# A change to a kernel

A Trainium2 kernel in raw Bass. Each change is traced through the code before it is run; then its result is given, and at the end why.

## The inputs

From the reference program:

~~~python
kernel_name = 'mk_lm_tower_d2_tok_ids2048_r4_48239a'
~~~

The reference program's inputs, by name, type and shape:

~~~text
x: int32 [8, 256]
L0_tok_Wq: float32 [4, 512, 128]
L0_tok_Wk: float32 [4, 512, 128]
L0_attn_Wr: float32 [2048, 512]
L0_attn_Wk: float32 [2048, 512]
L0_attn_Wv: float32 [2048, 512]
L0_attn_Wo: float32 [512, 2048]
L0_attn_time_decay: float32 [16, 128]
L0_attn_time_first: float32 [16, 128]
L0_attn_time_mix_k: float32 [1, 1, 512]
L0_attn_time_mix_v: float32 [1, 1, 512]
L0_attn_time_mix_r: float32 [1, 1, 512]
L0_ffn_w1: float32 [2048, 512]
L0_ffn_b1: float32 [2048]
L0_ffn_w2: float32 [512, 2048]
L0_ffn_b2: float32 [512]
L1_attn_Wq: float32 [512, 2048]
L1_attn_Wk: float32 [512, 2048]
L1_attn_Wv: float32 [512, 2048]
L1_attn_Wo: float32 [2048, 512]
L1_ffn_lut: float32 [16]
L1_ffn_gate_idx: int32 [1376, 512]
L1_ffn_up_idx: int32 [1376, 512]
L1_ffn_down_idx: int32 [512, 1376]
~~~

## The kernel

This version passes the check below. Parts that the changes do not touch are left out, as marked.

~~~python
from contextlib import ExitStack
import concourse.bass as bass
from concourse import mybir
ALU = mybir.AluOpType
ACT = mybir.ActivationFunctionType
AX = mybir.AxisListType
F32 = mybir.dt.float32
F16 = mybir.dt.float16
BF16 = mybir.dt.bfloat16
I32 = mybir.dt.int32
I16 = mybir.dt.int16
P = 128
B, S, D = 8, 256, 512
# ... lines 14 to 29 left out
M_GROUPS = HEADS // 4
# ... lines 31 to 54 left out
def build(nc, a):
    with ExitStack() as ctx:
# ... lines 57 to 80 left out
        ps = ctx.enter_context(nc.psum_tensor("ps", [P, 8, 512], F32))
# ... lines 82 to 124 left out
        prob_hi, prob_lo, pT_in = (sem(x) for x in (
            "prob_hi", "prob_lo", "pT_in"))
# ... lines 127 to 152 left out
        mv_ps, mv_hi, mv_lo, mo_ps, mo_hi, mo_lo, mw_ps, mw_acc = (sem(x) for x in (
            "mv_ps", "mv_hi", "mv_lo", "mo_ps", "mo_hi", "mo_lo", "mw_ps", "mw_acc"))
# ... lines 155 to 158 left out
        te, ve, se, ge = nc.tensor, nc.vector, nc.scalar, nc.gpsimd
# ... lines 160 to 170 left out
        def pe_project(u, bank, done, w, x, between=None):
            for kt in range(KT):
                if kt == 1 and between is not None:
                    between()
                for n, (i, j) in enumerate(PASSES):
                    mm = te.matmul(ps[:, bank, :], w(i, kt), x(j, kt), start=(kt == 0 and n == 0),
                                   stop=(kt == KT - 1 and n == 2))
            mm.then_inc(done, 1)
        def pe_scores(pe, u):
            pe.wait_ge(q_split, u + 1)
            pe.wait_ge(k_split, u + 1)
            for b in range(2):
                t0 = b * S
                first = ps[:, 2, b * P:b * P + P]
                second = ps[:, 3, b * S:b * S + S]
                for n, (i, j) in enumerate(PASSES):
                    te.matmul(first, qs[i][:, t0:t0 + P], ks[j][:, t0:t0 + P], start=(n == 0), stop=(n == 2))
                for n, (i, j) in enumerate(PASSES):
                    mm = te.matmul(second, qs[i][:, t0 + P:t0 + S], ks[j][:, t0:t0 + S], start=(n == 0), stop=(n == 2))
            mm.then_inc(scored, 1)
        def pe_transpose_probs(pe, u):
            pe.wait_ge(probs, u + 1)
            for b in range(2):
                for i in range(3):
                    at = b * 384 + i * P
                    mm = te.transpose(ps[:, 4 + b, i * P:i * P + P], prob[:, at:at + P], ident[:, :])
            mm.then_inc(pT_ps, 1)
        def act_q(act, u):
            act.wait_ge(q_ps, u + 1)
            se.activation(qs[0], ps[:, 0, :], ACT.Copy, scale=SCALE).then_inc(q_hi, 1)
        def act_k(act, u):
            act.wait_ge(k_ps, u + 1)
            se.activation(ks[0], ps[:, 1, :], ACT.Copy).then_inc(k_hi, 1)
        def dve_q(dve, u):
            dve.wait_ge(q_hi, u + 1)
            ve.scalar_tensor_tensor(qs[1], ps[:, 0, :], SCALE, qs[0], ALU.mult, ALU.subtract).then_inc(q_split, 1)
        def dve_k(dve, u):
            dve.wait_ge(k_hi, u + 1)
            ve.tensor_tensor(ks[1], ps[:, 1, :], ks[0], ALU.subtract).then_inc(k_split, 1)
        def dve_max(dve, u):
            dve.wait_ge(scored, u + 1)
            mask = causal.rearrange("p (b k) -> p b k", b=1).to_broadcast([P, 2, P])
            for x in (ps[:, 2, 0:S].rearrange("p (b k) -> p b k", b=2), ps[:, 3, :].rearrange("p (b k) -> p b k", b=2)[:, :, P:S]):
                ins = ve.tensor_tensor(x, x, mask, ALU.add)
            ins.then_inc(masked, 1)
            dve.wait_ge(masked, u + 1)
            ve.tensor_reduce(nmax[:, 0:2], ps[:, 2, 0:S].rearrange("p (b k) -> p b k", b=2), AX.X, ALU.max, negate=True)
            ve.tensor_reduce(nmax[:, 2:4], ps[:, 3, :].rearrange("p (b k) -> p b k", b=2), AX.X, ALU.max, negate=True).then_inc(row_max, 1)
        def act_exp(act, u):
            act.wait_ge(row_max, u + 1)
            for b in range(2):
                x = ps[:, 2, b * P:b * P + P]
                se.activation(x, x, ACT.Exp, bias=nmax[:, b:b + 1], accum_out=rsum[:, b:b + 1])
                x = ps[:, 3, b * S:b * S + S]
                last = se.activation(x, x, ACT.Exp, bias=nmax[:, 2 + b:3 + b], accum_out=rsum[:, 2 + b:3 + b])
            last.then_inc(exps, 1)
        def dve_norm(dve, u):
            dve.wait_ge(exps, u + 1)
            ve.reciprocal(rinv[:, :], rsum[:, :]).then_inc(inv_sum, 1)
            dve.wait_ge(inv_sum, u + 1)
            out = prob.rearrange("p (b k) -> p b k", b=2)
            w = rinv.rearrange("p (i b) -> p i b", i=2)
            ve.tensor_tensor(out[:, :, 0:P], ps[:, 2, 0:S].rearrange("p (b k) -> p b k", b=2),
                             w[:, 0, :].rearrange("p (b k) -> p b k", k=1).to_broadcast([P, 2, P]), ALU.mult)
            ve.tensor_tensor(out[:, :, P:384], ps[:, 3, :].rearrange("p (b k) -> p b k", b=2),
# ... lines 236 to 241 stand in the diff
            out = prob16[0].rearrange("p (b k) -> p b k", b=2)
            w = rinv.rearrange("p (i b) -> p i b", i=2)
            ve.tensor_tensor(out[:, :, 0:P], ps[:, 2, 0:S].rearrange("p (b k) -> p b k", b=2),
                             w[:, 0, :].rearrange("p (b k) -> p b k", k=1).to_broadcast([P, 2, P]), ALU.mult)
            ve.tensor_tensor(out[:, :, P:384], ps[:, 3, :].rearrange("p (b k) -> p b k", b=2),
                             w[:, 1, :].rearrange("p (b k) -> p b k", k=1).to_broadcast([P, 2, S]), ALU.mult).then_inc(prob_hi, 1)
            dve.wait_ge(prob_hi, n + 1)
            for b in range(2):
                at = b * 384
                ve.scalar_tensor_tensor(prob16[1][:, at:at + P], ps[:, 2, b * P:b * P + P], rinv[:, b:b + 1],
                                        prob16[0][:, at:at + P], ALU.mult, ALU.subtract)
                ins = ve.scalar_tensor_tensor(prob16[1][:, at + P:at + 384], ps[:, 3, b * S:b * S + S], rinv[:, 2 + b:3 + b],
                                              prob16[0][:, at + P:at + 384], ALU.mult, ALU.subtract)
# ... lines 255 to 260 stand in the diff
            act.wait_ge(pT_ps, u + 1)
            se.activation(pT[0].rearrange("p (b k) -> p b k", b=2), pT_view, ACT.Copy).then_inc(pT_hi, 1)
        def dve_pT(dve, u):
            dve.wait_ge(pT_hi, u + 1)
            ve.tensor_tensor(pT[1].rearrange("p (b k) -> p b k", b=2), pT_view,
                             pT[0].rearrange("p (b k) -> p b k", b=2), ALU.subtract).then_inc(pT_split, 1)
        TOK = [(0, 0), (0, 1), (1, 0), (0, 2), (1, 1), (2, 0), (0, 3), (1, 2), (3, 0), (2, 1), (1, 3), (2, 2), (3, 1), (2, 3), (3, 2), (3, 3)]
        def nth(l, c, layers):
            return sum(x in layers for x, _ in TOK[:TOK.index((l, c)) + 1])
        OUT_AT = [TOK.index((LAYERS - 1, c)) + 1 for c in range(NC)]
        def outs_before(u):
            return TPC * sum(x < u for x in OUT_AT)
        LN_UNIT = OUT_AT[0] + 2
        TOK_W = wa[:, 8192:16384].rearrange("p (i l q k d) -> p i l q k d", i=2, l=LAYERS, q=2, k=KT)
        def chunk_rows(half_, c, which):
            return act_T(4 + half_)[:, which:which + 3:2, c * CH:c * CH + 384]
        def p_rows(half_, c, b):
            return act_T(4 + half_)[:, 2 * b, c * CH:c * CH + 384]
        def p_cols(half_, c, b):
            return act_T(4 + half_)[:, 2 * b + 1, c * CH:c * CH + 384]
        def ew_tile(l, half_, tt):
            at = l % 2 * 8192 + tt * 512 + half_ * 256
            return h16[:, at:at + 256]
        def ew_pair(l, half_, c, b):
            at = l % 2 * 8192 + (c * TPC + 2 * b) * 512
            return h16[:, at:at + 1024].rearrange("p (t i d) -> p t i d", t=2, i=2)[:, :, half_, :]
        h16 = h_flat.bitcast(F16)
        def tok_project0(pe, u, c, q, bank, done):
            if q == 0:
                pe.wait_ge(enc_lo, KT * (c + 1))
                pe.wait_ge(w_ready, 1)
            pe_project(u, bank, done, lambda i, kt: TOK_W[:, i, 0, q, kt, :], lambda j, kt: tokT[j][:, kt, c * CH:c * CH + CH])
        def tok_project(pe, u):
            l, c = TOK[u]
            if u > OUT_AT[0]:
                pe.wait_ge(to_free, outs_before(u - 1))
            if l == 0:
                tok_project0(pe, u, c, 0, 0, q_ps)
                tok_project0(pe, u, c, 1, 1, k_ps)
                return
            if l == 1:
                pe.wait_ge(pT_split, TOK.index((0, c)) + 1)
            else:
                pe.wait_ge(pt_lo, nth(l - 1, c, (1, 2, 3)))
            pe.wait_ge(ew_lo, 2 * nth(l - 1, c, (0, 1, 2)))
            for q, done in ((0, q_ps), (1, k_ps)):
                for b in range(2):
                    for n, (i, j) in enumerate(PASSES):
                        te.matmul(ps[:, q, b * S:b * S + S], ew_tile(l, i, c * TPC + 2 * b)[:, q * P:q * P + P],
                                  p_cols(j, c, b)[:, 0:S], start=(n == 0), stop=False)
                    for n, (i, j) in enumerate(PASSES):
                        mm = te.matmul(ps[:, q, b * S + P:b * S + S], ew_tile(l, i, c * TPC + 2 * b + 1)[:, q * P:q * P + P],
                                       p_cols(j, c, b)[:, S:384], start=False, stop=(n == 2))
                mm.then_inc(done, 1)
        def ew_bank(u, b):
            return 7 if b == 1 else 6 if u == 0 or TOK[u - 1][0] == 0 else 2
        def tok_ew(pe, u, b):
            l, c = TOK[u]
            k = nth(l, c, (0, 1, 2)) - 1
            if b == 0:
                pe.wait_ge(enc_lo, KT * (c + 1))
                pe.wait_ge(w_ready, l + 2)
# ... lines 323 to 431 left out
        def ln_dve_x(dve, f, c, j):
# ... lines 433 to 438 left out
            ve.tensor_scalar(ln_x(e), h[:, tt, :].rearrange("p (k t) -> p k t", k=2), mv[:, tt, 0:1], rstd[:, tt:tt + 1], ALU.subtract,
# ... lines 440 to 450 left out
        def ln_act(act, f, c, j):
# ... lines 452 to 455 left out
            se.activation(tokT[0][:, :, tt * P:tt * P + P], src, ACT.Copy).then_inc(ln_hi, 1)
        def ln_dve_lo(dve, f, c, j):
# ... lines 458 to 461 left out
            ve.tensor_tensor(tokT[1][:, :, tt * P:tt * P + P], src, tokT[0][:, :, tt * P:tt * P + P],
                             ALU.subtract).then_inc(ln_done, 1)
# ... lines 464 to 524 left out
        MO_PAIRS = M_GROUPS // 2
        def at_most(value, most):
            if isinstance(value, int):
                return value
            return nc.s_assert_within(value, 0, most, skip_runtime_bounds_check_because="the last pair skips the branch")
        class Maybe:
            def __init__(self, eng, cond):
                self.eng, self.cond = eng, cond
            def __enter__(self):
                self.inner = None
                if self.cond is not None:
                    self.inner = self.eng.If(self.cond)
                    self.inner.__enter__()
            def __exit__(self, *e):
                if self.inner is not None:
                    self.inner.__exit__(*e)
# ... lines 541 to 575 left out
        def rw_act(act, c, n):
# ... lines 577 to 580 left out
            se.activation(r_buf, ps[:, 0, :], ACT.Sigmoid).then_inc(r_sb, 1)
# ... lines 582 to 584 left out
            se.activation(k_buf, ps[:, 1, :], ACT.Copy).then_inc(k_sb, 1)
# ... lines 586 to 588 left out
            se.activation(oT[t % 4][0], o_buf, ACT.Copy).then_inc(o_hi, 1)
# ... lines 590 to 620 left out
        def rw_dve_lo(dve, t):
            dve.wait_ge(o_hi, t + 1)
            ve.tensor_tensor(oT[t % 4][1], o_buf, oT[t % 4][0], ALU.subtract).then_inc(o_lo, 1)
# ... lines 624 to 732 left out
        def gdec_pool_split(pool, b):
# ... lines 734 to 739 left out
            ge.tensor_tensor(lo, x, hi, ALU.subtract).then_inc(gfree, 1)
        def split(pool, k, before, dst, nth, n=PW):
# ... lines 742 to 746 left out
            for x in range(0, n, CH):
                ins = ge.tensor_tensor(dst[1][:, x:x + CH], stg[:, k, x:x + CH], dst[0][:, x:x + CH], ALU.subtract)
# ... lines 749 to 790 left out
        def ff_act(act, t):
# ... lines 792 to 796 left out
            se.activation(f32_buf[t % 2], ps[:, t % 3, :], ACT.Gelu, bias=par[:, C_B1 + t % HEADS:C_B1 + t % HEADS + 1]).then_inc(g32, 1)
# ... lines 798 to 800 left out
            se.activation(gT[t % FF_BUF][0], f32_buf[t % 2], ACT.Copy).then_inc(g_hi, 1)
        def ff_dve(dve, t):
            dve.wait_ge(g_hi, t + 1)
            ve.tensor_tensor(gT[t % FF_BUF][1], f32_buf[t % 2], gT[t % FF_BUF][0], ALU.subtract).then_inc(g_lo, 1)
# ... lines 805 to 875 left out
            parts = [slice(at, at + CH) for at in range(0, PW, CH)]
            for q in parts:
                ins = ge.tensor_scalar(x[:, q], x[:, q], wsc[:, 4 + which:5 + which], magic, ALU.mult, ALU.add)
            ins.then_inc(pool_chain, 1)
            pool.wait_ge(pool_chain, nth * 2 + PC_FF + 1)
            for q in parts:
                ins = ge.tensor_scalar(x[:, q], x[:, q], -magic, 1.0, ALU.add, ALU.mult)
            ins.then_inc(pool_chain, 1)
            pool.wait_ge(pool_chain, nth * 2 + PC_FF + 2)
            for q in parts:
                ins = ge.tensor_scalar(dst[:, q], x[:, q], 1.0, -1.0, ALU.min, ALU.max)
            ins.then_inc(w_ready, 1)
        PC_FF = 0
        PC_MO = PC_FF + 4 * F_GROUPS
        MU = LAYERS * NC
        vT = [[planes[:, 4, (q * 2 + i) * 2048:(q * 2 + i) * 2048 + 2048].rearrange("p (t d) -> p t d", t=TPC) for i in range(2)] for q in range(2)]
        oH = [[[planes[:, 5, ((q * 4 + j) * 2 + i) * 512:((q * 4 + j) * 2 + i) * 512 + 512] for i in range(2)] for j in range(4)] for q in range(2)]
        VB, OB, FB = 7, 6, 7
        def mo_u(p, s, j):
            return p * 32 + MU + 4 * s + j
        def mo_q(pe, p, s, j, which, between=None):
            g, c = s // 4, s % 4
            slot = weight_slot("moba", g)
            u = mo_u(p, s, j)
            pe_project(u, which, k_ps if which else q_ps,
                       lambda i, kt: halves(slot, which)[i][:, kt * CH + j * P:kt * CH + j * P + P],
                       lambda i, kt: tokT[i][:, kt, c * CH:c * CH + CH], between)
        V_FIRST = [3, 4, 5, 6]
        MO_LOAD_AT = (1, 2, 21, 22, 23, 24, 37, 38)
        GL_LOAD_AT = (39, 40, 53, 54, 55)
        def mo_v(pe, p, s, j, bank=VB):
            g, c = s // 4, s % 4
            slot = weight_slot("moba", g)
            if c == 0 and j == 0 and not (isinstance(p, int) and s == 0):
                pe.wait_ge(w_ready, p * 8 + WR_MO + 4 * g + 4)
            if not (isinstance(p, int) and s == 0):
                pe.wait_ge(mv_lo, p * 32 + 4 * s + j)
                pe.wait_ge(mw_acc, p * 32 + 4 * s + j)
            tt = c * TPC + j
            for kt in range(KT):
                for z, (x, y) in enumerate(PASSES):
                    mm = te.matmul(ps[:, bank, :], tokT[x][:, kt, tt * P:tt * P + P], halves(slot, 2)[y][:, kt * CH:kt * CH + CH],
                                   start=(kt == 0 and z == 0), stop=(kt == KT - 1 and z == 2))
            mm.then_inc(mv_ps, 1)
        def mo_out(pe, p, s, tt, prev_slot):
            pe.wait_ge(mo_lo, p * 32 + 4 * s)
            pe.wait_ge(mw_acc, p * 32 + 4 * s + tt + 4)
            q = (s - 1) % 2
            pairs = [(oH[q][j][x][:, tt * P:tt * P + P], halves(prev_slot, 3)[y][:, j * D:j * D + D]) for j in range(4) for x, y in PASSES]
            for z, (x, y) in enumerate(pairs):
                mm = te.matmul(ps[:, FB, :], x, y, start=(z == 0), stop=(z == len(pairs) - 1))
            mm.then_inc(mw_ps, 1)
        TAIL_BANK = [FB, OB, FB, OB]
        def mo_out_tail(pe, tt, slot):
            n = MO_PAIRS * 32
            if tt == 0:
                pe.wait_ge(mo_lo, n)
                pe.wait_ge(mw_acc, n + 4)
            if tt >= 2:
                pe.wait_ge(mw_acc, n + 4 + tt - 1)
            pairs = [(oH[1][j][x][:, tt * P:tt * P + P], halves(slot, 3)[y][:, j * D:j * D + D]) for j in range(4) for x, y in PASSES]
            for z, (x, y) in enumerate(pairs):
                mm = te.matmul(ps[:, TAIL_BANK[tt], :], x, y, start=(z == 0), stop=(z == len(pairs) - 1))
            mm.then_inc(mw_ps, 1)
        def mo_pv(pe, p, s, j):
            pe.wait_ge(pT_in, (p * 32 + 4 * s + j) * 16 + 16)
            for b in range(2):
                for z, (x, y) in enumerate(PASSES):
                    te.matmul(ps[:, OB, b * S:b * S + S], vT[s % 2][x][:, 2 * b, j * P:j * P + P], pT[y][:, b * 384:b * 384 + S],
                              start=(z == 0), stop=False)
                for z, (x, y) in enumerate(PASSES):
                    mm = te.matmul(ps[:, OB, b * S + P:b * S + S], vT[s % 2][x][:, 2 * b + 1, j * P:j * P + P],
                                   pT[y][:, b * 384 + S:b * 384 + 384], start=False, stop=(z == 2))
            mm.then_inc(mo_ps, 1)
        def mo_rounds(eng, body):
            with eng.Fori(0, MO_PAIRS) as p:
                for s in range(8):
                    nstep = (p, s + 1) if s < 7 else (p + 1, 0)
                    cond = None if s < 7 else p < MO_PAIRS - 1
# ... lines 955 to 963 stand in the diff
                mo_v(pe, *nstep, j)
            if rcond is None:
                mo_q(pe, *nround, 1)
            else:
                with last_pair(pe, p, MO_PAIRS):
                    gl_pe_part(pe, 0, 0, 0)
                    gl_pe_part(pe, 0, 0, 1)
                    pe.wait_ge(prob_lo, MO_PAIRS * 32)
                    gl_pe_part(pe, 0, 1, 0)
                with Maybe(pe, rcond):
                    mo_q(pe, *nround, 1)
            with Maybe(pe, (p > 0) if s == 0 else None):
                if s < 7:
                    pe.wait_ge(mv_lo, p * 32 + 4 * (s + 1) + j + 1)
                else:
                    with Maybe(pe, scond):
                        pe.wait_ge(mv_lo, p * 32 + 4 * (s + 1) + j + 1)
                mo_out(pe, p, s, j, weight_slot("moba", ((s - 1) % 8) // 4))
# ... lines 982 to 997 stand in the diff
                act_k(act, mo_u(*nround))
# ... lines 999 to 1007 stand in the diff
            n = p * 32 + 4 * s + j
            dve.wait_ge(mv_hi, n + 1)
            ve.tensor_tensor(vT[s % 2][1][:, j, :], ps[:, bank, :], vT[s % 2][0][:, j, :], ALU.subtract).then_inc(mv_lo, 1)
        def mo_dve_acc(dve, p, s, tt, bank=FB):
# ... lines 1012 to 1023 stand in the diff
                dve_k(dve, mo_u(*nround))
            with Maybe(dve, (p > 0) if s == 0 else None):
                mo_dve_acc(dve, p, s, j)
# ... lines 1027 to 1035 stand in the diff
            if s >= 5:
                with last_pair(dve, p, MO_PAIRS):
                    dve.wait_ge(mw_acc, 8 + 49 + 4 * (s - 5) + j)
                    chain(ve.bn_stats(stat[:, j, :], h[:, (s - 5) * TPC + j, :]))
                    if j == TPC - 1:
                        ln_dve_rstd(dve, 3, s - 5, chain)
        GL_T = [(g, c) for g in range(3) for c in range(NC)]
        def gl_base(t):
            return sum(G_TILES[g] for g, _ in GL_T[:t])
        sg_buf = [w32(i * 512, 512) for i in range(2)]
        hT = [[[w16(1024 + ((q * 4 + m) * 2 + i) * 256, 512) for i in range(2)] for m in range(4)] for q in range(2)]
        def glu_halves(g, piece):
            if g < 2:
                return halves(weight_slot("glu", g), piece)
            if piece == 2:
                return [stg[:, 0, i * 1024:i * 1024 + 1024].bitcast(F16) for i in range(2)]
            slot = weight_slot("glu", 1 - piece)
            return [slot[:, 6 * PW + i * PW:7 * PW + i * PW] for i in range(2)]
        def gl_rows(g, m):
            return G_LAST if g == 2 and m == 2 else P
        def gl_pe_part(pe, t, m, piece):
            g, c = GL_T[t]
            n = gl_base(t) + m
            if m == 0 and piece == 0 and c == 0:
                if g < 2:
                    pe.wait_ge(w_ready, WR_GL + 3 * g + 3)
                else:
                    pe.wait_ge(gfree, GDEC_BLOCKS)
            if n >= 2 and piece == 0:
                pe.wait_ge(prod_sb, n - 1)
            for kt in range(KT):
                for z, (i, j) in enumerate(PASSES):
                    at = kt * G_TILES[g] * P + m * P
                    mm = te.matmul(ps[:, 2 * (n % 2) + piece, :], glu_halves(g, piece)[i][:, at:at + P],
                                   tokT[j][:, kt, c * CH:c * CH + CH], start=(kt == 0 and z == 0),
                                   stop=(kt == KT - 1 and z == 2))
            mm.then_inc((ga_ps, up_ps)[piece], 1)
        def gl_pe_proj(pe, t):
            for m in range(2 if t == 0 else 0, G_TILES[GL_T[t][0]]):
                gl_pe_part(pe, t, m, 0)
                gl_pe_part(pe, t, m, 1)
                if t == 1:
                    ln_pe(pe, 3, 3, m)
        def gl_pe_out(pe, t):
            g, c = GL_T[t]
            pe.wait_ge(gl_lo, gl_base(t + 1))
            if t == 0:
                pe.wait_ge(mw_acc, 8 + 64)
            for j in range(TPC):
                pairs = []
                for m in range(G_TILES[g]):
                    r = gl_rows(g, m)
                    pairs += [(hT[t % 2][m][x][0:r, j * P:j * P + P], glu_halves(g, 2)[y][0:r, m * D:m * D + D]) for x, y in PASSES]
                out_tile(pe, O_GL + 4 * t + j, 6 + j % 2, pairs)
        def gl_act_silu(act, t, m):
            n = gl_base(t) + m
            act.wait_ge(ga_ps, n + 1)
            if n >= 2:
                act.wait_ge(gl_lo, n - 1)
            se.activation(sg_buf[n % 2], ps[:, 2 * (n % 2), :], ACT.Silu).then_inc(silu_sb, 1)
        def gl_act_hi(act, t, m):
            n = gl_base(t) + m
            act.wait_ge(prod_sb, n + 1)
            if m == 0 and t >= 2:
                act.wait_ge(wo_ps, O_GL + 4 * t)
            se.activation(hT[t % 2][m][0], sg_buf[n % 2], ACT.Copy).then_inc(gl_hi, 1)
# ... lines 1102 to 1112 left out
        def gl_dve_lo(dve, t, m):
            n = gl_base(t) + m
            dve.wait_ge(gl_hi, n + 1)
            ve.tensor_tensor(hT[t % 2][m][1], sg_buf[n % 2], hT[t % 2][m][0], ALU.subtract).then_inc(gl_lo, 1)
# ... lines 1117 to 1123 left out
        def mix_act_copy(act, f, c, j):
# ... lines 1125 to 1132 left out
            se.activation(x_buf(c)[:, :, b, at:at + P], src, ACT.Copy).then_inc(ln_done, 1)
# ... lines 1134 to 1136 left out
        def mix_diff(dve, c, kt):
# ... lines 1138 to 1142 left out
            ve.tensor_tensor(mix_t(c, q % 2), x[:, kt, :, 1:257], x[:, kt, :, 0:256], ALU.subtract).then_inc(mix_tmp, 1)
# ... lines 1144 to 1153 left out
        def mix_lo_dve(dve, e):
            dve.wait_ge(mix_hi, e + 1)
            ve.tensor_tensor(mix_dst(e, 1), mix_out(e), mix_dst(e, 0), ALU.subtract).then_inc(mix_lo, 1)
# ... lines 1157 to 1165 left out
        def mix_hi_act(act, e):
            act.wait_ge(mix_y, e + 1)
            se.activation(mix_dst(e, 0), mix_out(e), ACT.Copy).then_inc(mix_hi, 1)
# ... lines 1169 to 1171 left out
        def rw_split_act(act, j, parts=range(2)):
            act.wait_ge(rw_stored[j % 2], 16 * (j // 2 + 1))
            for x in parts:
                act.wait_ge(rw32_in[x], 16 * (j + 1))
                at = j % 2 * 2 * PW + x * RW_HALF
                se.activation(wa[:, at:at + RW_HALF], stg[:, 0, x * RW_HALF:x * RW_HALF + RW_HALF], ACT.Copy).then_inc(rw_hi, 1)
        def rw_split_pool(pool, j):
            at = j % 2 * 2 * PW
            for z in range(2):
                pool.wait_ge(rw_hi, 2 * j + z + 1)
                for x in range(z * RW_HALF, z * RW_HALF + RW_HALF, CH):
                    ins = ge.tensor_tensor(wa[:, at + PW + x:at + PW + x + CH], stg[:, 0, x:x + CH], wa[:, at + x:at + x + CH], ALU.subtract)
# ... lines 1184 to 1258 left out
        def tok_act_out(act, c, tiles=range(TPC)):
            for n in tiles:
                act.wait_ge(to_ps, TPC * c + n + 1)
                se.activation(h[:, c * TPC + TOK_OUT[n], :], ps[:, TO_BANK[c][n], :], ACT.Copy).then_inc(to_free, 1)
        def tok_act_ew(act, u, b):
            l, c = TOK[u]
            act.wait_ge(ew_ps, 2 * nth(l, c, (0, 1, 2)) - 1 + b)
            se.activation(ew_pair(l + 1, 0, c, b), ps[:, ew_bank(u, b), :].rearrange("p (t d) -> p t d", t=2), ACT.Copy).then_inc(ew_hi, 1)
        def cols_act(act, ns):
            for n in ns:
                c = n // KT
                act.wait_ge(enc32, n + 1)
                se.activation(tokT[0][:, n % KT, c * CH:c * CH + CH], tok_tmp[n % 4], ACT.Copy).then_inc(enc_hi, 1)
# ... lines 1272 to 1274 left out
        def tok_w_act(act, i):
            act.wait_ge(stg_full[i % 2], 16 * (i // 2 + 1))
            se.activation(tok_w_dst(i, 0), stg[:, i % 2, 0:1024], ACT.Copy).then_inc(tw_hi, 1)
        def tok_act_pT(act, u):
            l, c = TOK[u]
            if l == 0:
                act.wait_ge(probs, u + 1)
                se.activation(chunk_rows(0, c, 0), prob.rearrange("p (b k) -> p b k", b=2), ACT.Copy).then_inc(p1_hi, 1)
                act.wait_ge(pT_ps, u + 1)
                se.activation(chunk_rows(0, c, 1), pT_view, ACT.Copy).then_inc(pT_hi, 1)
# ... lines 1285 to 1287 left out
        def tok_act_pt(act, u):
            act.wait_ge(pt_ps, nth(*TOK[u], (1, 2, 3)))
            se.activation(chunk_rows(0, TOK[u][1], 1), pT_view, ACT.Copy).then_inc(pt_hi, 1)
        def tok_act_abs(act, k):
            act.wait_ge(stg_full[1], 16 * (LAYERS // 2 + k + 1))
            col = k % 2 * 4 + k // 2
            se.activation(stg[:, 1, :], stg[:, 1, :], ACT.Abs, accum_out=wsum[:, col:col + 1]).then_inc(abs_done, 1)
        def rows_act(act, rows):
            for r in rows:
                act.wait_ge(row32, r + 1)
                se.activation(encR(0, r), tok_tmp[r % 4], ACT.Copy).then_inc(row_hi, 1)
        def tok_act_pr(act, u):
            act.wait_ge(pr_ps, nth(*TOK[u], (1, 2)))
            se.activation(chunk_rows(0, TOK[u][1], 0), ps[:, 6:8, 0:384], ACT.Copy).then_inc(pr_hi, 1)
# ... lines 1302 to 1379 left out
        def tok_dve_ew(dve, u, b):
            l, c = TOK[u]
            dve.wait_ge(ew_hi, 2 * nth(l, c, (0, 1, 2)) - 1 + b)
            ve.tensor_tensor(ew_pair(l + 1, 1, c, b), ps[:, ew_bank(u, b), :].rearrange("p (t d) -> p t d", t=2),
                             ew_pair(l + 1, 0, c, b), ALU.subtract).then_inc(ew_lo, 1)
# ... lines 1385 to 1395 left out
        def cols_lo(dve, ns):
            for n in ns:
                c = n // KT
                dve.wait_ge(enc_hi, n + 1)
                ve.tensor_tensor(tokT[1][:, n % KT, c * CH:c * CH + CH], tok_tmp[n % 4], tokT[0][:, n % KT, c * CH:c * CH + CH],
                                 ALU.subtract).then_inc(enc_lo, 1)
# ... lines 1402 to 1407 left out
        def tok_dve_pT(dve, u):
            l, c = TOK[u]
            if l == 0:
                dve.wait_ge(p1_hi, nth(0, c, (0,)))
                ve.tensor_tensor(chunk_rows(1, c, 0), prob.rearrange("p (b k) -> p b k", b=2), chunk_rows(0, c, 0),
                                 ALU.subtract).then_inc(p1_lo, 1)
                dve.wait_ge(pT_hi, u + 1)
                ve.tensor_tensor(chunk_rows(1, c, 1), pT_view, chunk_rows(0, c, 1), ALU.subtract).then_inc(pT_split, 1)
            else:
                dve_pT(dve, u)
        def tok_dve_pt(dve, u):
            dve.wait_ge(pt_hi, nth(*TOK[u], (1, 2, 3)))
            ve.tensor_tensor(chunk_rows(1, TOK[u][1], 1), pT_view, chunk_rows(0, TOK[u][1], 1), ALU.subtract).then_inc(pt_lo, 1)
        def tok_dve_pr(dve, u):
            l, c = TOK[u]
            dve.wait_ge(pr_hi, nth(l, c, (1, 2)))
            ve.tensor_tensor(chunk_rows(1, c, 0), ps[:, 6:8, 0:384], chunk_rows(0, c, 0), ALU.subtract).then_inc(pr_lo, 1)
# ... lines 1425 to 1541 left out
        def _(sp):
# ... lines 1543 to 1667 left out
            for n in range(MO_PAIRS * 32):
# ... lines 1669 to 1675 left out
            sp.wait_ge(mo_ps, MO_PAIRS * 32)
            sp.wait_ge(mw_ps, 8 + MO_PAIRS * 32)
# ... lines 1678 to 1687 left out
        def _(pool):
            for i in range(LAYERS):
                pool.wait_ge(tw_hi, i + 1)
                for x in range(0, 1024, CH):
                    ins = ge.tensor_tensor(tok_w_dst(i, 1)[:, x:x + CH], stg[:, i % 2, x:x + CH], tok_w_dst(i, 0)[:, x:x + CH], ALU.subtract)
                ins.then_inc(w_ready, 1)
            for u in range(MU):
                for r in ROWS_AT.get(u - 1, ()):
                    pool.wait_ge(row_hi, r + 1)
                    ge.tensor_tensor(encR(1, r), tok_tmp[r % 4], encR(0, r), ALU.subtract).then_inc(row_lo, 1)
# ... lines 1698 to 1702 left out
                ternary(pool, k, P_FF[k] + g, k, dst, 2 * g + k)
            def slot_free(slot):
                last = max(q for q in range(RW_UNITS) if RW_SLOT[q] == slot)
                pool.wait_ge(rw_out, RG * (last + 1))
            for c in range(1, NC):
                ln_pool_chunk(pool, 0, c)
            pool.wait_ge(scale_done, 1)
            ln_pool_chunk(pool, 1, 0)
            slot_free(1)
            ffn_piece(0, 0)
            ffn_piece(0, 1)
            ln_pool_chunk(pool, 1, 1)
            ffn_piece(1, 0)
            ln_pool_chunk(pool, 1, 2)
            ffn_piece(1, 1)
            slot_free(0)
            ffn_piece(2, 0)
            ln_pool_chunk(pool, 1, 3)
            ffn_piece(2, 1), ffn_piece(3, 0), ffn_piece(3, 1)
            def mo_w(g, pieces=range(4)):
                for k in pieces:
                    split(pool, k % 2, P_MO[k % 2] + 2 * g + k // 2, halves(weight_slot("moba", g), k), PC_MO + 4 * g + k)
            pool.wait_ge(rw_out, HEADS * NC)
            mo_w(0, (0,))
            ln_pool_chunk(pool, 2, 0)
            mo_w(0, (1, 2, 3))
            for c in range(1, NC):
                ln_pool_chunk(pool, 2, c)
            pool.wait_ge(ff_out, NF)
            mo_w(1)
            for g in (2, 3):
                pool.wait_ge(mw_ps, 8 + 16 * (g - 1))
                mo_w(g)
            def gl_w(g):
                for k in range(3):
                    i = 3 * g + k
                    n = (G_WIDTH if k < 2 else D_WIDTH)[g]
                    split(pool, i % 2, P_GL[i % 2] + i // 2, halves(weight_slot("glu", g), k, n), PC_MO + 16 + i, n)
            pool.wait_ge(mw_ps, 8 + 48)
            gl_w(0)
            for c in range(NC):
                ln_pool_chunk(pool, 3, c)
            gl_w(1)
            for b in range(GDEC_BLOCKS):
                gdec_pool_split(pool, b)
        @block.scalar
        def _(act):
            se.dma_start(stg[:, 0, 0:1024], a["tok_w"][0]).then_inc(stg_full[0], 16)
            se.dma_start(stg[:, 1, 0:1024], a["tok_w"][1]).then_inc(stg_full[1], 16)
            tok_act(act)
            se.activation(wtmp[:, :], par[:, C_DECAY:C_DECAY + HEADS], ACT.Exp).then_inc(act_chain, 1)
            act.wait_ge(act_chain, 1)
            se.activation(wdec[:, :], wtmp[:, :], ACT.Exp, scale=-1.0).then_inc(act_chain, 1)
            rw_act_all(act)
            ff_act_all(act)
            act.wait_ge(g_lo, NF)
            act_q(act, MU)
            act_k(act, MU)
            for j in range(TPC):
                mo_act_v(act, 0, 0, j, V_FIRST[j])
            ln_chunk(act, ln_act, 2, NC - 1)
            act_exp(act, MU)
# ... lines 1765 to 1770 stand in the diff
            gl_act_hi(act, 0, 1)
            ln_act(act, 3, 2, 3)
            for t in range(len(GL_T)):
                gl_act(act, t)
        @block.vector
        def _(dve):
            k = [0]
            def chain(ins):
                k[0] += 1
                ins.then_inc(dve_chain, 1)
                dve.wait_ge(dve_chain, k[0])
            ve.memset(ones, 1.0)
            ve.memset(wsum[:, :], 0.0).then_inc(wo_ps, 4)
            ve.memset(half[:, :], -0.5).then_inc(wo_acc, 2)
            ve.memset(nmax[:, :], 0.0).then_inc(rw_stored[0], 16)
            ve.memset(wsc[:, :], 0.0).then_inc(rw_stored[1], 16)
            ve.memset(rsum[:, :], 0.0).then_inc(dec_out, 16)
            ve.memset(stat[:, :, :], 0.0).then_inc(dec_chain, 1)
            ve.memset(mv[:, :, :], 0.0).then_inc(mw_ps, 8)
            ve.memset(rstd[:, :], 0.0).then_inc(mw_acc, 8)
            def setup():
                dve.wait_ge(rest_in, 80)
                lut = par[:, C_LUT:C_LUT + 16].bitcast(I32).rearrange("p (j b) -> p j b", b=2)
                ve.tensor_tensor(lutx[:, :], lut[:, :, 0], lut[:, :, 1], ALU.bitwise_xor)
                ve.tensor_copy(causal[:, :], mask32[:, 0:P])
                chain(ve.tensor_copy(tok_rows, tok_rows_i))
            dve.wait_ge(consts_in, 48)
            tok_dve(dve, chain, setup)
            dve.wait_ge(to_free, NT)
            dve.wait_ge(rw_lo, 2 * RW_PIECES)
            dve.wait_ge(abs_done, 2 * F_GROUPS)
            ve.memset(x_buf(1)[:, :, :, 0:1], 0.0).then_inc(setup_done, 1)
            for b in range(2):
                for x in (kv_buf, s_buf):
                    ins = ve.memset(x[:, b, 0:1], 0.0)
            dve.wait_ge(act_chain, 2)
            rw_dve_all(dve, chain)
            rw_dve_lo(dve, HEADS * NC - 1)
            ff_dve_all(dve, chain)
            dve_q(dve, MU)
            dve_k(dve, MU)
            mo_dve_v(dve, 0, 0, 0, V_FIRST[0])
            ff_dve_acc(dve, NC - 1)
            dve.wait_ge(ff_acc, TPC * NC)
            ln_dve_chunk(dve, 2, NC - 1, chain)
            mo_dve_v(dve, 0, 0, 1, V_FIRST[1])
            mo_dve_v(dve, 0, 0, 2, V_FIRST[2])
            ln_chunk(dve, ln_dve_x, 2, NC - 1)
            mo_dve_v(dve, 0, 0, 3, V_FIRST[3])
            dve_max(dve, MU)
            ln_chunk(dve, ln_dve_lo, 2, NC - 1)
# ... lines 1822 to 1827 stand in the diff
            mo_dve_acc(dve, MO_PAIRS, 0, 1, TAIL_BANK[1])
            gl_dve_prod(dve, 0, 1)
            gl_dve_lo(dve, 0, 0)
            ln_dve_lo(dve, 3, 2, 2)
            mo_dve_acc(dve, MO_PAIRS, 0, 2, TAIL_BANK[2])
            gl_dve_lo(dve, 0, 1)
            ln_dve_lo(dve, 3, 2, 3)
            mo_dve_acc(dve, MO_PAIRS, 0, 3, TAIL_BANK[3])
            dve.wait_ge(mw_acc, 8 + 64)
            ln_dve_chunk(dve, 3, 3, chain)
            ln_chunk(dve, ln_dve_x, 3, 3)
            def gdec_step(t, at):
                b = 3 * t - 5 + (at // 2 if at < 4 else 2)
                if 0 <= b < GDEC_BLOCKS:
                    if at in (0, 2, 4):
                        gdec_dve_mask(dve, b)
                    if at in (0, 2, 5):
                        gdec_dve_leaves(dve, b)
                    if at in (1, 3, 6):
                        gdec_dve_pick(dve, b)
            for t in range(len(GL_T)):
                gl_dve(dve, t, gdec_step)
                for j in range(TPC):
                    if t > 0:
                        accumulate(dve, O_GL + 4 * (t - 1) + j, 6 + j % 2, GL_T[t - 1][1] * TPC + j)
                    gdec_step(t, 4 + j)
            for j in range(TPC):
                accumulate(dve, O_GL + 44 + j, 6 + j % 2, 12 + j)
        @block.tensor
        def _(pe):
            tok_pe(pe)
            pe.wait_ge(to_free, 3 * TPC)
            pe.wait_ge(scale_done, 1)
            rw_pe(pe)
            ff_pe(pe)
            pe.wait_ge(mv_lo, 1)
            pe_scores(pe, MU)
            for j in range(1, TPC):
                pe.wait_ge(ff_acc, TPC * (NC - 1) + j)
                mo_v(pe, 0, 0, j, V_FIRST[j])
            for j in range(TPC):
                if j == 0:
                    pe.wait_ge(ff_acc, TPC * NC)
                else:
                    pe.wait_ge(mv_lo, j + 1)
# ... lines 1873 to 1878 stand in the diff
            ln_pe(pe, 3, 2, 2)
            mo_out_tail(pe, 2, weight_slot("moba", 1))
            ln_pe(pe, 3, 2, 3)
            mo_out_tail(pe, 3, weight_slot("moba", 1))
            gl_pe_proj(pe, 0)
            for t in range(len(GL_T)):
                if t < len(GL_T) - 1:
                    if t in (1, 2):
                        pe.wait_ge(ln_done, 48 + 4 * (t + 2))
                    gl_pe_proj(pe, t + 1)
                gl_pe_out(pe, t)
def kernel(**inputs):
    import numpy as np
    import concourse.bacc as bacc
    from concourse.bass_utils import run_bass_kernel_spmd
    x = np.asarray(inputs["x"])
    W = {k: np.asarray(v) for k, v in inputs.items()}
    def rows(w, n):
        return w.reshape(-1, P, n).transpose(1, 0, 2)
    def flat(*parts):
        return np.concatenate([p.reshape(P, -1) for p in parts], axis=1)
    def pad(w, n, axis):
        out = np.zeros([n if i == axis else s for i, s in enumerate(w.shape)], w.dtype)
        out[(slice(None),) * axis + (slice(0, w.shape[axis]),)] = w
        return out
    tok_w = np.stack([flat(rows(W["L0_tok_Wq"][i], P), rows(W["L0_tok_Wk"][i], P)) for i in range(LAYERS)])
    r, k, v = (W["L0_attn_" + n].T for n in ("Wr", "Wk", "Wv"))
    o = W["L0_attn_Wo"].T
    n = RG * P
    rw_w = np.stack([q for g in range(R_GROUPS) for q in (
        flat(rows(r[:, g * n:g * n + n], n), rows(k[:, g * n:g * n + n], n)),
        flat(rows(v[:, g * n:g * n + n], n), rows(o[g * n:g * n + n], D)))])
    w1, w2 = W["L0_ffn_w1"].T, W["L0_ffn_w2"].T
    ff_w = np.stack([q for g in range(F_GROUPS) for q in (
        flat(rows(w1[:, g * CH:g * CH + CH], CH)), flat(rows(w2[g * CH:g * CH + CH], D)))])
    mq, mk, mvv, mo = (W["L1_attn_" + n] for n in ("Wq", "Wk", "Wv", "Wo"))
    mo_w = np.stack([q for g in range(M_GROUPS) for q in (
        *(flat(rows(w[:, g * CH:g * CH + CH], CH)) for w in (mq, mk, mvv)), flat(rows(mo[g * CH:g * CH + CH], D)))])
    full = sum(G_TILES) * P
    gi, ui = (pad(W[n].T, full, 1) for n in ("L1_ffn_gate_idx", "L1_ffn_up_idx"))
    di = pad(W["L1_ffn_down_idx"].T, full, 0)
    parts, at = [], 0
    for t in G_TILES:
        parts += [rows(gi[:, at:at + t * P], t * P), rows(ui[:, at:at + t * P], t * P), rows(di[at:at + t * P], D)]
        at += t * P
    glu_idx = flat(*parts)
    def cols(w):
        return w.reshape(-1, P).T
    par = flat(cols(W["L0_attn_time_mix_r"]), cols(W["L0_attn_time_mix_k"]), cols(W["L0_attn_time_mix_v"]),
               cols(W["L0_attn_time_decay"]), cols(W["L0_attn_time_first"]), cols(W["L0_ffn_b1"]),
               np.broadcast_to(W["L1_ffn_lut"], (P, 16)))
    f = np.float32
    pos = np.arange(S, dtype=f)[:, None]
    div = np.exp(-(np.log(f(10000.0)) / f(D)) * np.arange(0, D, 2, dtype=f))
    enc = np.zeros((S, D), f)
    enc[:, 0::2] = np.sin(pos * div)
    enc[:, 1::2] = np.cos(pos * div)
    i = np.arange(P)
    consts = np.concatenate([
        np.eye(P, dtype=f), np.where(i[None, :] > i[:, None], f(-1e30), f(0)),
        (i[:, None] + P * np.arange(KT)[None, :]).astype(f),
        np.broadcast_to(np.arange(D, dtype=f), (P, D)), flat(rows(enc.T, S)), flat(rows(enc, D))], axis=1)
# ... lines 1941 to 1953 left out
~~~

## The check

Each version is built for the chip and then run in the instruction-level simulator with its race detector on. The run must end, and the outputs must be finite and agree with the reference within bounds. A version can fail by a data race, a semaphore race, a deadlock, NaN or inf, wrong values, a read of memory that it has not written, or a refusal by the build. The simulator fills memory that was never written with NaN and refuses most reads of bytes that still belong to an earlier tile. The race detector takes semaphore waits and drains, with what follows from them, as order. Queue order serves between TensorE's matmuls and transposes, except in the row-tile case below; on another engine it does not order a compute instruction's write after an earlier compute instruction's read, whatever the distance. It also counts as data races, when nothing orders them, two engines on one PSUM bank and 32-partition quadrant, reads included; two matmuls from different row tiles of one tiling mode into one bank and quadrant; and two Pool instructions in which different Q7 cores both read or both write the same 16 partitions, the cores being counted from each operand's start partition. A wait on an engine's compute instruction covers its earlier compute instructions. Most reads of SBUF or PSUM bytes last written under another tensor's name are refused, padding included.

## Change 1, to the kernel above

~~~diff
--- before.py
+++ after.py
@@ -236,6 +236,8 @@
                              w[:, 1, :].rearrange("p (b k) -> p b k", k=1).to_broadcast([P, 2, S]), ALU.mult).then_inc(probs, 1)
         def dve_norm16(dve, u):
             n = u - MU
+            if not (isinstance(n, int) and n == 0):
+                dve.wait_ge(pT_in, n * 16)
             dve.wait_ge(exps, u + 1)
             ve.reciprocal(rinv[:, :], rsum[:, :]).then_inc(inv_sum, 1)
             dve.wait_ge(inv_sum, u + 1)
@@ -255,6 +257,8 @@
             ins.then_inc(prob_lo, 1)
         def sp_pT(sp, n):
             sp.wait_ge(prob_lo, n + 1)
+            if n > 0:
+                sp.wait_ge(mo_ps, n)
             sp.dma_start_transpose(pT_all, prob_all).then_inc(pT_in, 16)
         pT_view = ps[:, 4:6, 0:384]
         def act_pT(act, u):
@@ -955,9 +959,13 @@
                     for j in range(4):
                         nround = (p, s, j + 1) if j < 3 else (*nstep, 0)
                         body(p, s, j, nround, nstep, cond if j == 3 else None, cond)
+        def last_of(p, s, j):
+            return (p, s, j - 1) if j > 0 else (p, s - 1, 3) if s > 0 else (p - 1, 7, 3)
         def mo_pe(pe, p, s, j, nround, nstep, rcond, scond):
             with Maybe(pe, rcond):
                 mo_q(pe, *nround, 0)
+            with Maybe(pe, (p > 0) if s == 0 and j == 0 else None):
+                mo_pv(pe, *last_of(p, s, j))
             if s == 0 and j == 0:
                 pe.wait_ge(ln_done, 48)
             with Maybe(pe, scond):
@@ -982,16 +990,21 @@
             if s >= 6:
                 with last_pair(pe, p, MO_PAIRS):
                     ln_pe(pe, 3, s - 6, j)
-            mo_pv(pe, p, s, j)
             with Maybe(pe, rcond):
+                pe.wait_ge(prob_lo, p * 32 + 4 * s + j + 1)
                 pe_scores(pe, mo_u(*nround))
         def mo_act_v(act, p, s, j, bank=VB):
             n = p * 32 + 4 * s + j
             act.wait_ge(mv_ps, n + 1)
             se.activation(vT[s % 2][0][:, j, :], ps[:, bank, :], ACT.Copy).then_inc(mv_hi, 1)
+        def mo_act_o(act, p, s, j):
+            act.wait_ge(mo_ps, p * 32 + 4 * s + j + 1)
+            se.activation(oH[s % 2][j][0], ps[:, OB, :], ACT.Copy).then_inc(mo_hi, 1)
         def mo_act(act, p, s, j, nround, nstep, rcond, scond):
             with Maybe(act, rcond):
                 act_q(act, mo_u(*nround))
+            with Maybe(act, (p > 0) if s == 0 and j == 0 else None):
+                mo_act_o(act, *last_of(p, s, j))
             with Maybe(act, scond):
                 mo_act_v(act, *nstep, j)
             with Maybe(act, rcond):
@@ -999,9 +1012,6 @@
             if s >= 6:
                 with last_pair(act, p, MO_PAIRS):
                     ln_act(act, 3, s - 6, j)
-            n = p * 32 + 4 * s + j
-            act.wait_ge(mo_ps, n + 1)
-            se.activation(oH[s % 2][j][0], ps[:, OB, :], ACT.Copy).then_inc(mo_hi, 1)
             with Maybe(act, rcond):
                 act_exp(act, mo_u(*nround))
         def mo_dve_v(dve, p, s, j, bank=VB):
@@ -1012,12 +1022,17 @@
             dve.wait_ge(mw_ps, p * 32 + 4 * s + tt + 5)
             x = h[:, ((s - 1) % 4) * TPC + tt, :]
             ve.tensor_tensor(x, ps[:, bank, :], x, ALU.add).then_inc(mw_acc, 1)
+        def mo_dve_o(dve, p, s, j):
+            dve.wait_ge(mo_hi, p * 32 + 4 * s + j + 1)
+            ve.tensor_tensor(oH[s % 2][j][1], ps[:, OB, :], oH[s % 2][j][0], ALU.subtract).then_inc(mo_lo, 1)
         def mo_dve(dve, p, s, j, nround, nstep, rcond, scond, chain):
             if s >= 6:
                 with last_pair(dve, p, MO_PAIRS):
                     ln_dve_x(dve, 3, s - 6, j)
             with Maybe(dve, rcond):
                 dve_q(dve, mo_u(*nround))
+            with Maybe(dve, (p > 0) if s == 0 and j == 0 else None):
+                mo_dve_o(dve, *last_of(p, s, j))
             with Maybe(dve, scond):
                 mo_dve_v(dve, *nstep, j)
             with Maybe(dve, rcond):
@@ -1027,9 +1042,6 @@
             if s >= 6:
                 with last_pair(dve, p, MO_PAIRS):
                     ln_dve_lo(dve, 3, s - 6, j)
-            n = p * 32 + 4 * s + j
-            dve.wait_ge(mo_hi, n + 1)
-            ve.tensor_tensor(oH[s % 2][j][1], ps[:, OB, :], oH[s % 2][j][0], ALU.subtract).then_inc(mo_lo, 1)
             with Maybe(dve, rcond):
                 dve_max(dve, mo_u(*nround))
                 dve_norm16(dve, mo_u(*nround))
@@ -1765,6 +1777,7 @@
             mo_rounds(act, lambda *x: mo_act(act, *x))
             gl_act_silu(act, 0, 0)
             gl_act_silu(act, 0, 1)
+            mo_act_o(act, MO_PAIRS - 1, 7, 3)
             ln_act(act, 3, 2, 0), ln_act(act, 3, 2, 1)
             gl_act_hi(act, 0, 0)
             ln_act(act, 3, 2, 2)
@@ -1822,6 +1835,7 @@
             dve_norm16(dve, MU)
             mo_rounds(dve, lambda *x: mo_dve(dve, *x, chain))
             ln_chunk(dve, ln_dve_x, 3, 2)
+            mo_dve_o(dve, MO_PAIRS - 1, 7, 3)
             mo_dve_acc(dve, MO_PAIRS, 0, 0, TAIL_BANK[0])
             gl_dve_prod(dve, 0, 0)
             ln_dve_lo(dve, 3, 2, 0), ln_dve_lo(dve, 3, 2, 1)
@@ -1873,6 +1887,7 @@
                 ln_pe(pe, 2, NC - 1, j)
             mo_rounds(pe, lambda *x: mo_pe(pe, *x))
             gl_pe_part(pe, 0, 1, 1)
+            mo_pv(pe, MO_PAIRS - 1, 7, 3)
             mo_out_tail(pe, 0, weight_slot("moba", 1))
             ln_pe(pe, 3, 2, 0), ln_pe(pe, 3, 2, 1)
             mo_out_tail(pe, 1, weight_slot("moba", 1))
~~~

### Trace

1. The hunks in order.
 - `dve_norm16`: new wait `pT_in >= n*16` before `rinv` and `prob16` are written, for n > 0.
 - `sp_pT`: new wait `mo_ps >= n` before the transpose writes `pT_all`.
 - `last_of` is new. `mo_pe` issues `mo_pv` for the previous round after `mo_q(nround, 0)`, touching bank 6 (`OB`), `pT`, `vT`.
 - End of `mo_pe`: `mo_pv` of the current round goes. A `prob_lo` wait stands before `pe_scores` (banks 2, 3).
 - `mo_act_o` becomes a helper, called for the previous round after `act_q`; its old place near the end is removed (bank 6, `oH` hi, `mo_hi`).
 - `mo_dve_o` likewise, after `dve_q` (bank 6, `oH` lo, `mo_lo`); old place removed.
 - After the loops: `mo_act_o`, `mo_dve_o`, `mo_pv`, each for `(MO_PAIRS - 1, 7, 3)`.

2. Counts. The Pool loop `for g in (2, 3)` over MoBA groups and 8 steps of 4 rounds per pair give M_GROUPS = 4 and MO_PAIRS = 2, so 64 rounds, n = 0..63. Round 0 skips the moved call (`p > 0` false). Round 1 does pv(0), round 32 (p=1, s=0, j=0) does `last_of` = (0,7,3) = 31, round 63 does pv(62), and the tail does pv(63). `mo_ps`, `mo_hi` and `mo_lo` all reach 64. With p=1 the wait in `mo_pv` is (0*32+28+3)*16+16 = 512, which is transpose 31. The counts agree.

3. `pT` and `prob16`. Could transpose n overwrite `pT` under pv(n-1)? `sp.wait_ge(mo_ps, n)` closes it. Could norm16(n) overwrite `prob16` while transpose n-1 reads? `pT_in >= n*16` closes it. Transpose n needs `prob_lo` n+1, which follows that wait, so two transposes are never in flight on the shared `pT_in`. The Trainium skill (DMA page) warns that a shared DMA semaphore can be met by a later DMA's increments; that cannot occur here.

4. Is there a cycle? Norm16(2) in DVE round 1 needs transpose 1, which needs pv(0), issued in PE round 1 and needing only transpose 0. PE round 1 then waits `prob_lo >= 2`, given by DVE round 0. At the end, `pe.wait_ge(prob_lo, 64)` in round 63 needs norm16(63) in DVE round 62. That needs transpose 62, which needs `mo_ps >= 62`, that is pv(61), issued in PE round 62. No cycle appears.

5. Banks 2 and 3. The removed `mo_pv` carried the `pT_in` wait, which implied that norm16(n) had read them. The new `prob_lo >= n+1` before `pe_scores(n+1)` names the same instruction. Closed.

6. `vT`. In round (s,0), pv of (s-1,3) reads `vT[(s-1)%2]`, the plane that `mo_act_v(nstep, 0)` writes. `mo_v(nstep, 0)` is issued after that pv, and `act.wait_ge(mv_ps, n + 1)` covers the engine's earlier matmuls. DVE's half waits for `mv_hi`. Closed.

7. `oH`. In round (s,0), `mo_out` waits `mo_lo >= p*32+4*s`, met by `mo_dve_o(s-1,3)` placed earlier in the same DVE round. Buffer `oH[s%2][0]` is rewritten in round (s,1); its last reader is mo_out(s-1,3), issued before pv(s,0), whose `mo_ps` ACT awaits. Closed.

8. Bank 6: pv(m) writes all of `ps[:, OB, :]`. ACT copies it under `mo_hi`, then DVE subtracts from it under `mo_lo`. `mo_pv` itself waits only for `pT_in`. What orders pv(m) after `mo_dve_o(m-1)`?
 Middle trip, m = 9: pv(9) is in PE round 10. `mo_dve_o(8)` is in DVE round 9, before `mo_dve_v` and `dve_k`. In round 9 PE waited for `k_split` in `pe_scores`, and that increment comes after `mo_dve_o(8)` on DVE. A wait on an engine's compute instruction covers its earlier compute instructions, and `mo_dve_o` had waited for `mo_hi`, so ACT's read is covered too. Closed.
 First trip, m = 0: bank 6 was last read by `ln_dve_lo(dve, 2, NC - 1, 3)`. The `ln_done >= 48` wait in PE round 0 covers it.

9. Last trips of bank 6. pv(62), in round 63, follows pe_scores(63) of round 62. There `rcond` is None, so `k_split` covers `mo_dve_o(61)`. Closed.
 For pv(63), after the loop, `mo_dve_o(62)` is in DVE round 63 and must finish first. PE round 63 is p=1, s=7, j=3, with both `rcond` and `scond` false. `mo_q`, `mo_v`, the `mv_lo` wait and `pe_scores` are all skipped. The remaining waits after pv(62) are:
 - `pe.wait_ge(prob_lo, MO_PAIRS * 32)`: norm16(63), DVE round 62, earlier than `mo_dve_o(62)`.
 - `mo_out(1,7,3)`: `mo_lo >= 60`, and `mw_acc >= 67`, that is 8 plus 59 accumulations, the last in DVE round 62. Both are too early.
 - `gl_pe_part(0, ...)`: `w_ready` for the first GLU group, raised by Pool after `mw_ps >= 56`; none of Pool's waits up to it reaches DVE round 63. For n = 0 and 1 there is no `prod_sb` wait.
 - `ln_pe(3, 1, 3)`: its body is left out. Its matching DVE input `ln_dve_x(3, 1, 3)` stands at the head of DVE round 63, ahead of `mo_dve_o(62)`.
 - `pT_in >= 1024` in pv(63): SP needs `prob_lo >= 64` and the new `mo_ps >= 63`. The latter says that pv(62) wrote the bank, not that anyone read it.

10. Could `ln_pe(3,1,3)` carry the order through a later DVE instruction? The DVE instructions after `mo_dve_o(62)` in round 63 are `mo_dve_acc(7,3)`, `ln_dve_lo(3,1,3)` and the bn_stats. The lo half subtracts what that transpose produces, so it cannot be awaited before it. Nothing in the printed lines gives a reason for the transpose to wait for the accumulation or the statistics of a later chunk. The hidden lines could only save this by such an unrelated wait.

11. What closed this before the change? The old `mo_lo(62)` stood in DVE round 62 before `dve_max` and norm16(63), so `prob_lo >= 64` covered both bank 6 reads. The move puts the reads after that increment, and no printed wait replaces it. `mo_out_tail` waits `mo_lo >= 64` only after pv(63).

12. So pv(63) may write bank 6 while ACT's `mo_act_o(62)` or DVE's subtraction still reads it. PE has mo_out(7,3), `ln_pe` and one GLU part in between, so the timing may come out harmless, but no semaphore orders it. The Trainium skill's PSUM page says that TensorE writing against another engine's read in one bank and quadrant collides. The detector judges by order.

13. Remaining places. `mo_out_tail(1)` writes bank 6 after `mo_lo >= 64`: closed. ACT's silu pair now precedes `mo_act_o(63)`. It needs `ga_ps >= 2`, already given before pv(63), so there is no deadlock. Whether `sg_buf` overlies anything pv(63) still reads rests on `w32`, which is left out.

14. Weighing: the counts, `pT`, `prob16`, `vT` and `oH` hold. The unordered pair is pv(63) against the reads of pv(62) on bank 6, once, at the loop's exit where the guarded waits drop out. The forecast is a data race.

Verdict before the run: it fails with a data race (chance of passing: 12 in 100).

### Result

The version failed with a data race.

~~~text
PsumBankConflict: PSUM bank conflict (core 0): PE WRITE(ps) and the earlier Activation READ(ps) both use PSUM bank 6, partitions 0-31, and nothing orders them: the earlier instruction is Activation instruction #1190 and engine PE is only synchronized with Activation instructions through #1189.
Prior Instruction I-3575 : ACT Activation wait:S[mo_ps]>=R[Activation_tmp_3220] out=[dt.float16@planes_set+47104:[[49152, 128], [1, 512]]] in=[dt.float32@ps_set+3072:[[4096, 128], [1, 512]], 0, 1, 0] func=ActivationFunctionType.Copy  update:S[mo_hi]++1
Current Instruction I-19388 :  PE Matmult wait:S[pT_in]>=1024 out=[dt.float32@ps_set+3072:[[4096, 128], [1, 256]]] in=[dt.float16@work_set+3584:[[14860, 128], [1, 256]], dt.float16@planes_set+37248:[[49152, 128], [1, 128]]] start_tensor_calc=True stop_tensor_calc=False tile_size=(128, 128) tile_position=(0, 0) 
~~~

## Trying a fix

Steps 9 and 12 found this. The later Matmult, with its `S[pT_in]>=1024`, is `mo_pv(pe, MO_PAIRS - 1, 7, 3)`; Activation #1190, reading bank 6 and raising `mo_hi`, is `mo_act_o` of round 62. A wait for `mo_lo` at 63 orders both of that round's readers.

~~~diff
--- before.py
+++ after.py
@@ -1888,4 +1888,5 @@
             mo_rounds(pe, lambda *x: mo_pe(pe, *x))
             gl_pe_part(pe, 0, 1, 1)
+            pe.wait_ge(mo_lo, MO_PAIRS * 32 - 1)
             mo_pv(pe, MO_PAIRS - 1, 7, 3)
             mo_out_tail(pe, 0, weight_slot("moba", 1))
~~~

Increment 63 of `mo_lo` is DVE's subtraction for round 62, which itself waited for ACT's `mo_hi`, so both bank 6 reads precede the write. It needs only pv(62), already issued, so no cycle arises; increment 64 comes after pv(63), so the wait counts cleanly. Inside the loop `k_split` still gives the order. A fault in left-out buffer layouts, with the silu pair now earlier, is the remaining risk and looks small. Chance of passing: 89 in 100.

The patched version passed the check.

The run confirms the wait for `mo_lo` at 63; the patched version was not run on a chip. It is a cure: both bank 6 reads of unit 62 now come before `pv(63)`. It adds no order beyond those reads, and only the overlap that was the race is given up. The tries' "round 62" is the attention unit: its copy and subtraction stand in round 63. The printed lines show no other place to mend.

## Why change 1 failed

The deciding rule, two engines on one bank and quadrant with no order between them, comes from the check. The Trainium skill's PSUM page says that such overlap raises an error on the chip and corrupts readers, so the missing order is a real hazard there; whether the timings overlap was not run. Before the change, both reads stood ahead of `dve_norm16` for unit 63, so its `prob_lo` increment covered them.

The trace in hindsight. Two details are false. Step 10's list of the DVE instructions after `mo_dve_o(62)` in round 63 leaves out `ln_dve_rstd(dve, 3, s - 5, chain)`, which follows the bn_stats there because `j == TPC - 1`. Step 12 puts one GLU part between `pv(62)` and `pv(63)`. There are four: (0, 0, 0), (0, 0, 1) and (0, 1, 0) in round 63, and (0, 1, 1) after the loop. The verdict does not rest on either: `ln_dve_rstd` is called for the same later chunk as the statistics, and none of the four parts waits for the bank 6 reads. Steps 9 and 11 decided the case, and their counts hold.

The result settles the doubt of step 10: the left-out body of `ln_pe` adds no order that covers the copy. Step 2's MO_PAIRS = 2 was inferred, and the message's `pT_in` count confirms 64 units. Step 13 left `w32` open; the patched version shows no fault there in the simulator.

To carry over. When a PSUM evacuation is moved one round later in a software pipeline, look for the wait that orders the next write of that bank after the read in the last round, where the guarded prefetch waits drop out. A count of the bank's writes, such as `mo_ps`, does not show that it was read.
